# Decoupled text and image-prompt cross-attention as a hand-synchronised two-block kernel: key/value setup, then a five-engine pipeline over 512-query groups

A Trainium2 kernel in raw Bass, reviewed for correctness before it was run.

## The reference

~~~python
import numpy as np
import jax
import jax.numpy as jnp
def _softmax(x, axis=-1):
    return jax.nn.softmax(x, axis=axis)
def _gelu(x):
    return jax.nn.gelu(x, approximate=True)
def _silu(x):
    return jax.nn.silu(x)
def _sigmoid(x):
    return jax.nn.sigmoid(x)
def _layernorm(x, axis=-1, eps=1e-05):
    m = jnp.mean(x, axis=axis, keepdims=True)
    v = jnp.var(x, axis=axis, keepdims=True)
    return (x - m) / jnp.sqrt(v + eps)
def _scatter_add(tgt, idx, src, axis=0):
    return tgt.at[idx].add(src)
def _segment_sum(src, seg, n):
    return jax.ops.segment_sum(src, seg, n)
kernel_name = 'mk_xattn_seq_d1_seqx_r2_f6096f'
def setup_inputs(seed: int=0):
    np.random.seed(seed)
    _w = jnp.asarray
    def _rec_inputs():
        import jax
        import jax.numpy as jnp
        _rk = jax.random.key(seed)
        x = -0.000296 + 1 * jax.random.normal(jax.random.fold_in(_rk, 1), (8, 1024, 640), jnp.float32)
        _lenS = 1024 - jax.random.randint(jax.random.fold_in(_rk, 7), (8,), 0, max(1, 1024 // 4) + 1, jnp.int32)
        _lenS2 = 64 - jax.random.randint(jax.random.fold_in(_rk, 8), (8,), 0, max(1, 64 // 4) + 1, jnp.int32)
        _ctx_2048P = jax.random.normal(jax.random.fold_in(_rk, 11), (8, 16, 1024), jnp.float32)
        _ctx_2048c = jax.random.dirichlet(jax.random.fold_in(_rk, 511), 0.3 * jnp.ones((16,), jnp.float32), (8, 64))
        _ctx_2048t = jnp.einsum('bsk,bkd->bsd', _ctx_2048c, _ctx_2048P)
        _ctx_2048t = _ctx_2048t * jax.lax.rsqrt(jnp.mean(jnp.square(_ctx_2048t)) + 1e-12) * 0.953939
        ctx_2048 = 0.00118529 + 0.99962 * (_ctx_2048t + 0.3 * jax.random.normal(jax.random.fold_in(_rk, 611), (8, 64, 1024), jnp.float32))
        fside_Bx4x4_0 = jax.random.uniform(jax.random.fold_in(_rk, 12), (8, 4, 4), jnp.float32, 0.0, 0.981965)
        return (x, ctx_2048, fside_Bx4x4_0)
    x, ctx_2048, fside_Bx4x4_0 = _rec_inputs()
    def _L0_xattn_setup():
        import jax, jax.numpy as jnp
        import numpy as np
        HEADS = 20
        NUM_IP_TOKENS = 4
        NUM_DUMMY_TOKENS = 4
        IP_SCALE = 1.0
        ASPECT_RATIO = 1.0
        NEG = -10000.0
        def _grid_hw(seq_len, aspect_ratio):
            width = int((seq_len / aspect_ratio) ** 0.5)
            height = seq_len // width
            while width * height != seq_len:
                if width * height < seq_len:
                    width += 1
                else:
                    width -= 1
                height = seq_len // width
            return (height, width)
        def _sdpa(q, k, v, mask=None):
            dh = q.shape[-1]
            scores = jnp.einsum('bhqd,bhkd->bhqk', q, k) / jnp.sqrt(jnp.asarray(dh, q.dtype))
            if mask is not None:
                scores = scores + mask
            probs = jax.nn.softmax(scores, axis=-1)
            return jnp.einsum('bhqk,bhkd->bhqd', probs, v)
        def _split_heads(x, heads):
            b, l, d = x.shape
            return x.reshape(b, l, heads, d // heads).transpose(0, 2, 1, 3)
        def _merge_heads(x):
            b, h, l, dh = x.shape
            return x.transpose(0, 2, 1, 3).reshape(b, l, h * dh)
        def _ip_mask(bbox, batch_size, seq_len, dtype):
            M = bbox.shape[1]
            height, width = _grid_hw(seq_len, ASPECT_RATIO)
            x = jnp.linspace(0.0, 1.0, width, dtype=dtype)
            y = jnp.linspace(0.0, 1.0, height, dtype=dtype)
            yg, xg = jnp.meshgrid(y, x, indexing='ij')
            xg = xg.reshape(-1)
            yg = yg.reshape(-1)
            x1, y1, x2, y2 = (bbox[..., 0:1], bbox[..., 1:2], bbox[..., 2:3], bbox[..., 3:4])
            inside = (xg >= x1) & (xg <= x2) & (yg >= y1) & (yg <= y2)
            ip_mask = jnp.where(inside, 0.0, NEG).astype(dtype)
            ip_mask = jnp.transpose(ip_mask, (0, 2, 1))[:, None]
            ip_mask = jnp.repeat(ip_mask, NUM_IP_TOKENS // M, axis=-1)
            dummy = jnp.where(jnp.any(inside, axis=1), NEG, 0.0).astype(dtype)
            dummy = jnp.repeat(dummy[:, None, :, None], NUM_DUMMY_TOKENS, axis=-1)
            return jnp.concatenate([dummy, ip_mask], axis=-1)
        key = jax.random.key(seed)
        ks = jax.random.split(key, 12)
        B, S, D, C = (4, 2048, 640, 1024)
        text_len, M = (77, 4)
        hidden_states = jax.random.normal(ks[0], (B, S, D), jnp.float32)
        encoder_hidden_states = jax.random.normal(ks[1], (B, text_len + NUM_IP_TOKENS + NUM_DUMMY_TOKENS, C), jnp.float32)
        p1 = jax.random.uniform(ks[2], (B, M, 2), jnp.float32)
        p2 = jax.random.uniform(ks[3], (B, M, 2), jnp.float32)
        bbox = jnp.concatenate([jnp.minimum(p1, p2), jnp.maximum(p1, p2)], axis=-1)
        s = 0.02
        w_q = jax.random.normal(ks[4], (D, D), jnp.float32) * s
        w_k = jax.random.normal(ks[5], (C, D), jnp.float32) * s
        w_v = jax.random.normal(ks[6], (C, D), jnp.float32) * s
        w_k_ip = jax.random.normal(ks[7], (C, D), jnp.float32) * s
        w_v_ip = jax.random.normal(ks[8], (C, D), jnp.float32) * s
        w_out = jax.random.normal(ks[9], (D, D), jnp.float32) * s
        b_out = jnp.zeros((D,), jnp.float32)
        return {'hidden_states': hidden_states, 'encoder_hidden_states': encoder_hidden_states, 'bbox': bbox, 'w_q': w_q, 'w_k': w_k, 'w_v': w_v, 'w_k_ip': w_k_ip, 'w_v_ip': w_v_ip, 'w_out': w_out, 'b_out': b_out}
    _L0_xattn_all = _L0_xattn_setup()
    _L0_xattn_in = {k: v for k, v in _L0_xattn_all.items() if k in ('w_q', 'w_k', 'w_v', 'w_k_ip', 'w_v_ip', 'w_out', 'b_out')}
    del _L0_xattn_all
    return {'x': x, 'ctx_2048': ctx_2048, 'fside_Bx4x4_0': fside_Bx4x4_0, 'L0_xattn_w_q': _L0_xattn_in['w_q'], 'L0_xattn_w_k': _L0_xattn_in['w_k'], 'L0_xattn_w_v': _L0_xattn_in['w_v'], 'L0_xattn_w_k_ip': _L0_xattn_in['w_k_ip'], 'L0_xattn_w_v_ip': _L0_xattn_in['w_v_ip'], 'L0_xattn_w_out': _L0_xattn_in['w_out'], 'L0_xattn_b_out': _L0_xattn_in['b_out']}
def reference(x, ctx_2048, fside_Bx4x4_0, L0_xattn_w_q, L0_xattn_w_k, L0_xattn_w_v, L0_xattn_w_k_ip, L0_xattn_w_v_ip, L0_xattn_w_out, L0_xattn_b_out):
    import jax
    import jax.numpy as jnp
    def _L0_xattn_ref(hidden_states, encoder_hidden_states, bbox, w_q, w_k, w_v, w_k_ip, w_v_ip, w_out, b_out):
        import jax, jax.numpy as jnp
        import numpy as np
        HEADS = 20
        NUM_IP_TOKENS = 4
        NUM_DUMMY_TOKENS = 4
        IP_SCALE = 1.0
        ASPECT_RATIO = 1.0
        NEG = -10000.0
        def _grid_hw(seq_len, aspect_ratio):
            width = int((seq_len / aspect_ratio) ** 0.5)
            height = seq_len // width
            while width * height != seq_len:
                if width * height < seq_len:
                    width += 1
                else:
                    width -= 1
                height = seq_len // width
            return (height, width)
        def _sdpa(q, k, v, mask=None):
            dh = q.shape[-1]
            scores = jnp.einsum('bhqd,bhkd->bhqk', q, k) / jnp.sqrt(jnp.asarray(dh, q.dtype))
            if mask is not None:
                scores = scores + mask
            probs = jax.nn.softmax(scores, axis=-1)
            return jnp.einsum('bhqk,bhkd->bhqd', probs, v)
        def _split_heads(x, heads):
            b, l, d = x.shape
            return x.reshape(b, l, heads, d // heads).transpose(0, 2, 1, 3)
        def _merge_heads(x):
            b, h, l, dh = x.shape
            return x.transpose(0, 2, 1, 3).reshape(b, l, h * dh)
        def _ip_mask(bbox, batch_size, seq_len, dtype):
            M = bbox.shape[1]
            height, width = _grid_hw(seq_len, ASPECT_RATIO)
            x = jnp.linspace(0.0, 1.0, width, dtype=dtype)
            y = jnp.linspace(0.0, 1.0, height, dtype=dtype)
            yg, xg = jnp.meshgrid(y, x, indexing='ij')
            xg = xg.reshape(-1)
            yg = yg.reshape(-1)
            x1, y1, x2, y2 = (bbox[..., 0:1], bbox[..., 1:2], bbox[..., 2:3], bbox[..., 3:4])
            inside = (xg >= x1) & (xg <= x2) & (yg >= y1) & (yg <= y2)
            ip_mask = jnp.where(inside, 0.0, NEG).astype(dtype)
            ip_mask = jnp.transpose(ip_mask, (0, 2, 1))[:, None]
            ip_mask = jnp.repeat(ip_mask, NUM_IP_TOKENS // M, axis=-1)
            dummy = jnp.where(jnp.any(inside, axis=1), NEG, 0.0).astype(dtype)
            dummy = jnp.repeat(dummy[:, None, :, None], NUM_DUMMY_TOKENS, axis=-1)
            return jnp.concatenate([dummy, ip_mask], axis=-1)
        B, S, D = hidden_states.shape
        residual = hidden_states
        end_pos = encoder_hidden_states.shape[1] - (NUM_IP_TOKENS + NUM_DUMMY_TOKENS)
        text = encoder_hidden_states[:, :end_pos]
        ip_h = encoder_hidden_states[:, end_pos:]
        q = _split_heads(hidden_states @ w_q, HEADS)
        k = _split_heads(text @ w_k, HEADS)
        v = _split_heads(text @ w_v, HEADS)
        out_text = _sdpa(q, k, v)
        out_text = _merge_heads(out_text)
        mask_ip = _ip_mask(bbox, B, S, hidden_states.dtype)
        k_ip = _split_heads(ip_h @ w_k_ip, HEADS)
        v_ip = _split_heads(ip_h @ w_v_ip, HEADS)
        out_ip = _merge_heads(_sdpa(q, k_ip, v_ip, mask=mask_ip))
        out = out_text + IP_SCALE * out_ip
        out = out @ w_out + b_out
        out = out + residual
        return out
    x = _L0_xattn_ref(x, ctx_2048, fside_Bx4x4_0, L0_xattn_w_q, L0_xattn_w_k, L0_xattn_w_v, L0_xattn_w_k_ip, L0_xattn_w_v_ip, L0_xattn_w_out, L0_xattn_b_out)
    return x
_drawn_inputs = setup_inputs
def setup_inputs(seed=0):
    import zlib
    import numpy as np
    out = dict(_drawn_inputs(seed))
    spreads = {'L0_xattn_b_out': (0.0, 0.1)}
    factors = {'L0_xattn_w_k': 2.785}
    for name, (base, spread) in spreads.items():
        noise = np.random.default_rng([zlib.crc32(name.encode()), seed]).standard_normal(out[name].shape)
        drawn = base * np.exp(spread * noise) if base else spread * noise
        out[name] = jnp.asarray(drawn.astype(out[name].dtype))
    for name, factor in factors.items():
        out[name] = (out[name] * factor).astype(out[name].dtype)
    return out
~~~

## The kernel

A first version; none has passed the check yet.

The kernel computes the whole attention layer in raw engine streams with explicit semaphores. A first block splits the weights and context into float32r high and low parts, builds scaled keys, values and the box mask, and parks keys and values in DRAM scratch. A second block runs 16 groups of 512 queries. In it the next group's x transposes and Q projection, the current softmax and PV, and the previous group's output projection overlap, and every product is three float32r matmuls for near-fp32 accuracy. Text and IP keys share one 64-column score block with separate maxima and sums, so a single PV product adds the two attentions.

~~~python
from contextlib import ExitStack
import concourse.bass as bass
from concourse import mybir
F32 = mybir.dt.float32
F32R = mybir.dt.float32r
ACT = mybir.ActivationFunctionType
ALU = mybir.AluOpType
AX = mybir.AxisListType
P = 128
HEADS, DH = 20, 32
NIP = 8
BOXES = 4
NEG = -10000.0
GRID = 32
GQ = 512
GT = GQ // P
RING = 4
def attention_kernel(nc, x, ctx, bbox, w_q, w_k, w_v, w_k_ip, w_v_ip, w_out, b_out, grid_x, grid_y, out):
    B, S, D = x.shape
    KEYS, C = ctx.shape[1:]
    NTEXT = KEYS - NIP
    KD, KC = D // P, C // P
    NG = B * S // GQ
    GPB = S // GQ
    TPB = S // P
    HPT = P // DH
    PAIRS = HEADS // 2
    CW = HPT * KEYS
    SW = HEADS * KEYS
    UNITS = GT * SW // 512
    HALF = D // 2
    PB = 2 * NTEXT
    NPB = B // 2
    TT, TI = B * NTEXT, B * NIP
    SCALE = float(DH) ** -0.5
    x_g = x.rearrange("b (h t p) d -> (b h) p t d", t=GT, p=P)
    out_t = out.rearrange("b (h t p) d -> (b h) t p d", t=GT, p=P)
    k_scratch = nc.dram_tensor("k_scratch", (P, B, KD * KEYS), F32).ap()
    v_scratch = nc.dram_tensor("v_scratch", (B, KEYS, D), F32).ap()
    whole = ExitStack()
    with whole:
        def sb(name, shape, dt=F32, stack=whole):
            return stack.enter_context(nc.sbuf_tensor(name, shape, dt))
        def sem(name):
            return whole.enter_context(nc.semaphore(name))
        bank = [whole.enter_context(nc.psum_tensor(f"bank{i}", [P, 512], F32)) for i in range(8)]
        ident = sb("ident", [P, P])
        wq_hi, wq_lo = sb("wq_hi", [P, KD, D], F32R), sb("wq_lo", [P, KD, D], F32R)
        wo_hi, wo_lo = sb("wo_hi", [P, KD, D], F32R), sb("wo_lo", [P, KD, D], F32R)
        xin = sb("xin", [P, 2, GT, D])
        mask = sb("mask", [P, B * TPB, NIP])
        bias = sb("bias", [P, D])
        x_loaded = [sem("x_loaded0"), sem("x_loaded1")]
        small_loaded = sem("small_loaded")
        ident_zeroed, ident_made = sem("ident_zeroed"), sem("ident_made")
        setup = ExitStack()
        with setup:
            ctx_text = sb("ctx_text", [PB, NPB, C], F32, setup)
            ctx_ip = sb("ctx_ip", [TI, C], F32, setup)
            ctxT_hi = sb("ctxT_hi", [P, KC, TT + TI], F32R, setup)
            ctxT_lo = sb("ctxT_lo", [P, KC, TT + TI], F32R, setup)
            w_raw = sb("w_raw", [P, RING, D], F32, setup)
            w_hi = sb("w_hi", [P, RING, D], F32R, setup)
            w_lo = sb("w_lo", [P, RING, D], F32R, setup)
            k_all = sb("k_all", [P, B, KD, KEYS], F32, setup)
            k_ip = sb("k_ip", [P, D], F32, setup)
            v_text = sb("v_text", [PB, NPB, D], F32, setup)
            v_ip = sb("v_ip", [P, D], F32, setup)
            boxes = sb("boxes", [P, B * BOXES, 4], F32, setup)
            gx, gy = sb("gx", [P, 1], F32, setup), sb("gy", [P, TPB], F32, setup)
            in_x = sb("inside_x", [P, 2, B * BOXES], F32, setup)
            in_y = sb("inside_y", [P, 2, B * BOXES, TPB], F32, setup)
            inside = sb("inside", [P, B, BOXES, TPB], F32, setup)
            any_in = sb("any_in", [P, B, TPB], F32, setup)
            chunks = [(w, k) for w in (w_v, w_k, w_k_ip, w_v_ip) for k in range(KC)]
            KV_CHUNKS = len(chunks)
            chunks += [(w, k) for w in (w_q, w_out) for k in range(KD)]
            V0, K0, KI0, VI0 = (i * KC for i in range(4))
            WQ0, WO0 = KV_CHUNKS, KV_CHUNKS + KD
            def split_dst(c):
                if c < WQ0:
                    return w_hi[:, c % RING, :], w_lo[:, c % RING, :]
                if c < WO0:
                    return wq_hi[:, c - WQ0, :], wq_lo[:, c - WQ0, :]
                return wo_hi[:, c - WO0, :], wo_lo[:, c - WO0, :]
            ctx_loaded = sem("ctx_loaded")
            w_loaded = [sem(f"w_loaded{i}") for i in range(RING)]
            w_hi_done, w_lo_done, w_used = sem("w_hi_done"), sem("w_lo_done"), sem("w_used")
            ctxT_ready, ctxT_hi_done, ctxT_lo_done = sem("ctxT_ready"), sem("ctxT_hi_done"), sem("ctxT_lo_done")
            v_text_ready, k_text_ready = sem("v_text_ready"), sem("k_text_ready")
            k_ip_ready, v_ip_ready, k_ipT_ready = sem("k_ip_ready"), sem("v_ip_ready"), sem("k_ipT_ready")
            v_text_act, v_text_dve = sem("v_text_act"), sem("v_text_dve")
            k_text_act, k_text_dve = sem("k_text_act"), sem("k_text_dve")
            k_ip_act, k_ip_dve = sem("k_ip_act"), sem("k_ip_dve")
            v_ip_act, v_ip_dve, k_ipT_act = sem("v_ip_act"), sem("v_ip_dve"), sem("k_ipT_act")
            mask_step, scratch_stored = sem("mask_step"), sem("scratch_stored")
            with nc.Block() as block:
                @block.sync
                def _(sp):
                    pairs = ctx.rearrange("(i j) k c -> j k i c", j=2)
                    for j in range(2):
                        sp.dma_start(ctx_text[j * NTEXT:(j + 1) * NTEXT, :, :], pairs[j, 0:NTEXT, :, :]).then_inc(ctx_loaded, 16)
                    for b in range(B):
                        sp.dma_start(ctx_ip[b * NIP:(b + 1) * NIP, :], ctx[b, NTEXT:KEYS, :]).then_inc(ctx_loaded, 16)
                    for c, (w, k) in enumerate(chunks):
                        if c >= RING:
                            sp.wait_ge(w_lo_done, c - RING + 1)
                        sp.dma_start(w_raw[:, c % RING, :], w[k * P:(k + 1) * P, :]).then_inc(w_loaded[c % RING], 16)
                    v_pairs = v_scratch.rearrange("(i j) k d -> j k i d", j=2)
                    sp.wait_ge(v_text_act, NPB)
                    sp.wait_ge(v_text_dve, NPB)
                    for j in range(2):
                        sp.dma_start(v_pairs[j, 0:NTEXT, :, :], v_text[j * NTEXT:(j + 1) * NTEXT, :, :]).then_inc(scratch_stored, 16)
                    sp.wait_ge(v_ip_act, 1)
                    sp.wait_ge(v_ip_dve, 1)
                    for b in range(B):
                        sp.dma_start(v_scratch[b, NTEXT:KEYS, :], v_ip[P - TI + b * NIP:P - TI + (b + 1) * NIP, :]).then_inc(scratch_stored, 16)
                    sp.wait_ge(k_text_act, (KD + 1) // 2)
                    sp.wait_ge(k_text_dve, KD // 2)
                    sp.wait_ge(k_ipT_act, 2)
                    sp.dma_start(k_scratch.rearrange("p b n -> p (b n)"), k_all[:].rearrange("p b m k -> p (b m k)")).then_inc(scratch_stored, 16)
                    sp.wait_ge(scratch_stored, 16 * (3 + B))
                @block.gpsimd
                def _(pool):
                    nc.gpsimd.memset(ident[:], 0.0).then_inc(ident_zeroed, 1)
                    pool.wait_ge(ident_zeroed, 1)
                    nc.gpsimd.affine_select(out=ident[:], in_=ident[:], compare_op=ALU.not_equal, fill=1.0, base=0,
                                            pattern=[[-1, P]], channel_multiplier=1).then_inc(ident_made, 1)
                    for c in range(len(chunks)):
                        hi, lo = split_dst(c)
                        pool.wait_ge(w_hi_done, c + 1)
                        nc.gpsimd.tensor_tensor(lo, w_raw[:, c % RING, :], hi.bitcast(F32), ALU.subtract).then_inc(w_lo_done, 1)
                @block.scalar
                def _(act):
                    for u in range(2):
                        act.dma_start(xin[:, u, :, :], x_g[u]).then_inc(x_loaded[u], 16)
                    act.dma_start(bias[:], b_out.rearrange("(o d) -> o d", o=1).broadcast_to([P, D])).then_inc(small_loaded, 16)
                    act.dma_start(boxes[:].rearrange("p n f -> p (n f)"),
                                  bbox.rearrange("(o b) m f -> o (b m f)", o=1).broadcast_to([P, B * BOXES * 4])).then_inc(small_loaded, 16)
                    act.dma_start(gx[:], grid_x).then_inc(small_loaded, 16)
                    act.dma_start(gy[:], grid_y).then_inc(small_loaded, 16)
                    def round_chunk(c):
                        act.wait_ge(w_loaded[c % RING], 16 * (c // RING + 1))
                        if RING <= c < WQ0:
                            w, k = divmod(c - RING, KC)
                            if k == KC - 1:
                                act.wait_ge(*((v_text_ready, 2 * NPB), (k_text_ready, KD), (k_ip_ready, 2))[w])
                            else:
                                act.wait_ge(w_used, w * (KC - 1) + k + 1)
                        nc.scalar.activation(split_dst(c)[0], w_raw[:, c % RING, :], ACT.Copy).then_inc(w_hi_done, 1)
                    for k in range(KC):
                        act.wait_ge(ctxT_ready, k + 1)
                        nc.scalar.activation(ctxT_hi[:, k, :], bank[k][:], ACT.Copy).then_inc(ctxT_hi_done, 1)
                    for c in range(V0, K0 + RING):
                        round_chunk(c)
                    for i in range(NPB):
                        act.wait_ge(v_text_ready, 2 * i + 1)
                        nc.scalar.activation(v_text[:, i, 0:HALF], bank[2 * i][0:PB, 0:HALF], ACT.Copy).then_inc(v_text_act, 1)
                    for c in range(K0 + RING, KI0 + RING):
                        round_chunk(c)
                    for m in range(0, KD, 2):
                        act.wait_ge(k_text_ready, m + 1)
                        nc.scalar.activation(k_all[:, :, m, 0:NTEXT], bank[m][:, 0:TT].rearrange("p (b k) -> p b k", b=B),
                                             ACT.Copy, scale=SCALE).then_inc(k_text_act, 1)
                    for c in range(KI0 + RING, VI0 + RING):
                        round_chunk(c)
                    act.wait_ge(k_ip_ready, 1)
                    nc.scalar.activation(k_ip[:, 0:HALF], bank[5][:, 0:HALF], ACT.Copy).then_inc(k_ip_act, 1)
                    for c in range(VI0 + RING, len(chunks)):
                        round_chunk(c)
                    act.wait_ge(v_ip_ready, 1)
                    nc.scalar.activation(v_ip[:, 0:HALF], bank[7][:, 0:HALF], ACT.Copy).then_inc(v_ip_act, 1)
                    for n, (m0, m1) in enumerate(((0, KD - 1), (KD - 1, KD))):
                        act.wait_ge(k_ipT_ready, n + 1)
                        nc.scalar.activation(
                            k_all[:, :, m0:m1, NTEXT:KEYS].rearrange("p b m k -> p m b k"),
                            bank[1 + n][:, 0:(m1 - m0) * P].rearrange("p (m n) -> p m n", n=P)[:, :, P - TI:P].rearrange("p m (b k) -> p m b k", b=B),
                            ACT.Copy, scale=SCALE).then_inc(k_ipT_act, 1)
                @block.vector
                def _(dve):
                    for k in range(KC):
                        dve.wait_ge(ctxT_hi_done, k + 1)
                        nc.vector.tensor_tensor(ctxT_lo[:, k, :], bank[k][:], ctxT_hi[:, k, :].bitcast(F32), ALU.subtract).then_inc(ctxT_lo_done, 1)
                    steps = [0]
                    def step(ins):
                        ins.then_inc(mask_step, 1)
                        steps[0] += 1
                        dve.wait_ge(mask_step, steps[0])
                    def edge(f, cols=None):
                        e = boxes[:, :, f]
                        return e if cols is None else e.unsqueeze(2).broadcast_to([P, B * BOXES, cols])
                    dve.wait_ge(small_loaded, 64)
                    y_all = gy[:].unsqueeze(1).broadcast_to([P, B * BOXES, TPB])
                    nc.vector.tensor_scalar(in_x[:, 0, :], edge(0), gx[:, 0:1], None, ALU.is_le)
                    nc.vector.tensor_scalar(in_x[:, 1, :], edge(2), gx[:, 0:1], None, ALU.is_ge)
                    nc.vector.tensor_tensor(in_y[:, 0, :, :], y_all, edge(1, TPB), ALU.is_ge)
                    step(nc.vector.tensor_tensor(in_y[:, 1, :, :], y_all, edge(3, TPB), ALU.is_le))
                    step(nc.vector.tensor_tensor(in_x[:, 0, :], in_x[:, 0, :], in_x[:, 1, :], ALU.mult))
                    step(nc.vector.tensor_tensor(in_y[:, 0, :, :], in_y[:, 0, :, :], in_y[:, 1, :, :], ALU.mult))
                    ins_all = inside[:].rearrange("p b m t -> p (b m) t")
                    step(nc.vector.tensor_tensor(ins_all, in_y[:, 0, :, :], in_x[:, 0, :].unsqueeze(2).broadcast_to([P, B * BOXES, TPB]), ALU.mult))
                    step(nc.vector.tensor_reduce(any_in[:], inside[:].rearrange("p b m t -> p b t m"), AX.X, ALU.max))
                    mask_b = mask[:].rearrange("p (b t) k -> p b t k", b=B)
                    for n in range(BOXES):
                        nc.vector.tensor_scalar(mask_b[:, :, :, n], any_in[:], NEG, None, ALU.mult)
                        last = nc.vector.tensor_scalar(mask_b[:, :, :, BOXES + n], inside[:, :, n, :], 1.0, -NEG, ALU.subtract, ALU.mult)
                    step(last)
                    for i in range(NPB):
                        dve.wait_ge(v_text_ready, 2 * i + 2)
                        nc.vector.tensor_copy(v_text[:, i, HALF:D], bank[2 * i + 1][0:PB, 0:HALF]).then_inc(v_text_dve, 1)
                    for m in range(1, KD, 2):
                        dve.wait_ge(k_text_ready, m + 1)
                        nc.vector.tensor_scalar(k_all[:, :, m, 0:NTEXT], bank[m][:, 0:TT].rearrange("p (b k) -> p b k", b=B),
                                                SCALE, None, ALU.mult).then_inc(k_text_dve, 1)
                    dve.wait_ge(k_ip_ready, 2)
                    nc.vector.tensor_copy(k_ip[:, HALF:D], bank[6][:, 0:HALF]).then_inc(k_ip_dve, 1)
                    dve.wait_ge(v_ip_ready, 2)
                    nc.vector.tensor_copy(v_ip[:, HALF:D], bank[0][:, 0:HALF]).then_inc(v_ip_dve, 1)
                @block.tensor
                def _(pe):
                    pe.wait_ge(ident_made, 1)
                    pe.wait_ge(ctx_loaded, 16 * (2 + B))
                    for k in range(KC):
                        cols = slice(k * P, (k + 1) * P)
                        for i in range(NPB):
                            nc.tensor.transpose(bank[k][:, i * PB:(i + 1) * PB], ctx_text[:, i, cols], ident[0:PB, 0:PB])
                        nc.tensor.transpose(bank[k][:, TT:TT + TI], ctx_ip[:, cols], ident[0:TI, 0:TI]).then_inc(ctxT_ready, 1)
                    def three(dst, a_hi, a_lo, b_hi, b_lo, first, last):
                        nc.tensor.matmul(dst, a_hi, b_hi, start=first, stop=False)
                        nc.tensor.matmul(dst, a_hi, b_lo, start=False, stop=False)
                        return nc.tensor.matmul(dst, a_lo, b_hi, start=False, stop=last)
                    def tokens_times_w(c, toks, h, dst, first, last):
                        k, s, cols = c % KC, c % RING, slice(h * HALF, (h + 1) * HALF)
                        return three(dst, ctxT_hi[:, k, toks], ctxT_lo[:, k, toks], w_hi[:, s, cols], w_lo[:, s, cols], first, last)
                    pe.wait_ge(ctxT_lo_done, KC)
                    for k in range(KC):
                        pe.wait_ge(w_lo_done, V0 + k + 1)
                        for n in range(2 * NPB):
                            i, h = n // 2, n % 2
                            ins = tokens_times_w(V0 + k, slice(i * PB, (i + 1) * PB), h, bank[n][0:PB, 0:HALF], k == 0, k == KC - 1)
                            if k == KC - 1:
                                ins.then_inc(v_text_ready, 1)
                        if k < KC - 1:
                            ins.then_inc(w_used, 1)
                    for k in range(KC):
                        pe.wait_ge(w_lo_done, K0 + k + 1)
                        s = (K0 + k) % RING
                        for m in range(KD):
                            if k == 0:
                                pe.wait_ge(v_text_dve if m % 2 else v_text_act, m // 2 + 1)
                            rows = slice(m * P, (m + 1) * P)
                            ins = three(bank[m][:, 0:TT], w_hi[:, s, rows], w_lo[:, s, rows], ctxT_hi[:, k, 0:TT], ctxT_lo[:, k, 0:TT],
                                        k == 0, k == KC - 1)
                            if k == KC - 1:
                                ins.then_inc(k_text_ready, 1)
                        if k < KC - 1:
                            ins.then_inc(w_used, 1)
                    ip_toks = slice(TT + TI - P, TT + TI)
                    for k in range(KC):
                        pe.wait_ge(w_lo_done, KI0 + k + 1)
                        for h in range(2):
                            if k == 0:
                                pe.wait_ge(v_text_act if h else v_text_dve, NPB if h else NPB - 1)
                            ins = tokens_times_w(KI0 + k, ip_toks, h, bank[5 + h][:, 0:HALF], k == 0, k == KC - 1)
                            if k == KC - 1:
                                ins.then_inc(k_ip_ready, 1)
                        if k < KC - 1:
                            ins.then_inc(w_used, 1)
                    for k in range(KC):
                        pe.wait_ge(w_lo_done, VI0 + k + 1)
                        for h in range(2):
                            if k == 0:
                                pe.wait_ge(k_text_act if h else v_text_dve, 1 if h else NPB)
                            ins = tokens_times_w(VI0 + k, ip_toks, h, bank[0 if h else 7][:, 0:HALF], k == 0, k == KC - 1)
                            if k == KC - 1:
                                ins.then_inc(v_ip_ready, 1)
                        if k < KC - 1:
                            ins.then_inc(w_used, 1)
                    pe.wait_ge(k_ip_act, 1)
                    pe.wait_ge(k_ip_dve, 1)
                    pe.wait_ge(k_text_dve, 1)
                    pe.wait_ge(k_text_act, 2)
                    for m in range(KD):
                        ins = nc.tensor.transpose(bank[1 + m // (KD - 1)][:, m % (KD - 1) * P:(m % (KD - 1) + 1) * P], k_ip[:, m * P:(m + 1) * P], ident[:])
                        if m >= KD - 2:
                            ins.then_inc(k_ipT_ready, 1)
        res = sb("res", [P, 2, GT, D])
        xT_hi, xT_lo = sb("xT_hi", [P, KD, GQ], F32R), sb("xT_lo", [P, KD, GQ], F32R)
        pT_hi, pT_lo, PT_RING = xT_hi, xT_lo, KD
        qT_hi, qT_lo = sb("qT_hi", [P, KD, GQ], F32R), sb("qT_lo", [P, KD, GQ], F32R)
        prob = sb("prob", [P, GT * SW])
        oT_hi, oT_lo = sb("oT_hi", [P, KD, GQ], F32R), sb("oT_lo", [P, KD, GQ], F32R)
        zero = sb("zero", [P, 1])
        k_raw, v_raw = sb("k_raw", [P, KD, KEYS]), sb("v_raw", [P, D])
        k_hi, k_lo = sb("k_hi", [P, KD, HPT, KEYS], F32R), sb("k_lo", [P, KD, HPT, KEYS], F32R)
        v_hi, v_lo = sb("v_hi", [P, PAIRS * P], F32R), sb("v_lo", [P, PAIRS * P], F32R)
        top, total, inv = sb("top", [P, GT, 2, HEADS]), sb("total", [P, GT, 2, HEADS]), sb("inv", [P, GT, 2, HEADS])
        s_bank, t_bank, p_bank, o_bank = bank[0:2], bank[2:4], bank[4:6], bank[6:8]
        k_raw_loaded, v_raw_loaded = sem("k_raw_loaded"), sem("v_raw_loaded")
        kv_zeroed, k_built, v_built, k_hi_built, v_hi_built = (sem(n) for n in ("kv_zeroed", "k_built", "v_built", "k_hi_built", "v_hi_built"))
        score_ready, xT_ready, q_ready, pT_ready, pv_ready, out_ready = (
            sem(n) for n in ("score_ready", "xT_ready", "q_ready", "pT_ready", "pv_ready", "out_ready"))
        score_copied, xT_hi_done, q_hi_done, pT_hi_done, pv_hi_done, exp_done = (
            sem(n) for n in ("score_copied", "xT_hi_done", "q_hi_done", "pT_hi_done", "pv_hi_done", "exp_done"))
        xT_lo_done, q_lo_done, pT_lo_done, pv_lo_done, max_done, sum_done, inv_done, out_done = (
            sem(n) for n in ("xT_lo_done", "q_lo_done", "pT_lo_done", "pv_lo_done", "max_done", "sum_done", "inv_done", "out_done"))
        mask_added, max_subbed, prob_done, res_done = (sem(n) for n in ("mask_added", "max_subbed", "prob_done", "res_done"))
        stored = [sem("stored0"), sem("stored1")]
        def wait(eng, s, value):
            if not (isinstance(value, int) and value <= 0):
                eng.wait_ge(s, value)
        def units_for_tile(t):
            return -(-(t + 1) * SW // 512)
        def tile(t):
            return prob[:, t * SW:(t + 1) * SW].rearrange("p (h k) -> p h k", k=KEYS)
        SPANS = ((0, NTEXT), (NTEXT, KEYS))
        with nc.Block() as block:
            @block.sync
            def _(sp):
                def load_k(b):
                    wait(sp, k_built, HPT * b)
                    sp.dma_start(k_raw[:].rearrange("p m k -> p (m k)"), k_scratch[:, b, :]).then_inc(k_raw_loaded, 16)
                def load_v(b):
                    wait(sp, v_built, 4 * b)
                    for h in range(2):
                        sp.dma_start(v_raw[h * KEYS:(h + 1) * KEYS, :], v_scratch[b]).then_inc(v_raw_loaded, 16)
                def load_x(g, u):
                    sp.wait_ge(xT_ready, KD * (g + 1))
                    sp.wait_ge(res_done, g + 1)
                    sp.dma_start(xin[:, u, :, :], x_g[g + 2]).then_inc(x_loaded[u], 16)
                def store(g, u, t):
                    sp.wait_ge(out_done, 2 * GT * g + 2 * (t + 1))
                    sp.dma_start(out_t[g, t], res[:, u, t, :]).then_inc(stored[u], 16)
                def group(g, u, b, stores, loads_x, loads_kv):
                    if loads_kv and u == 0:
                        load_k(b + 1)
                    if loads_kv and u == 1:
                        load_v(b + 1)
                    if stores:
                        store(g - 1, 1 - u, 0)
                        store(g - 1, 1 - u, 1)
                    if loads_x:
                        load_x(g, u)
                    if stores:
                        store(g - 1, 1 - u, 2)
                        store(g - 1, 1 - u, 3)
                load_k(0)
                load_v(0)
                group(0, 0, 0, False, True, True)
                with sp.Fori(0, B - 2) as i:
                    group(2 * i + 1, 1, i, True, True, True)
                    group(2 * i + 2, 0, i + 1, True, True, True)
                group(NG - 3, 1, B - 2, True, True, True)
                group(NG - 2, 0, B - 1, True, False, False)
                group(NG - 1, 1, B - 1, True, False, False)
                for t in range(GT):
                    store(NG - 1, 1, t)
                for u in range(2):
                    sp.wait_ge(stored[u], 16 * GT * NG // 2)
            @block.gpsimd
            def _(pool):
                def build_k(b):
                    pool.wait_ge(k_raw_loaded, 16 * (b + 1))
                    wait(pool, score_ready, UNITS * GPB * b)
                    for j in range(HPT):
                        rows = slice(j * DH, (j + 1) * DH)
                        nc.gpsimd.tensor_tensor(k_hi[rows, :, j, :], k_raw[rows, :, :], zero[rows, :].unsqueeze(2).broadcast_to([DH, KD, KEYS]), ALU.add).then_inc(k_hi_built, 1)
                    pool.wait_ge(k_hi_built, HPT * (b + 1))
                    for j in range(HPT):
                        rows = slice(j * DH, (j + 1) * DH)
                        nc.gpsimd.tensor_tensor(k_lo[rows, :, j, :], k_raw[rows, :, :], k_hi[rows, :, j, :].bitcast(F32), ALU.subtract).then_inc(k_built, 1)
                    pool.wait_ge(k_built, HPT * (b + 1))
                def v_cols(v, j):
                    half = v[j * KEYS:(j + 1) * KEYS, :].rearrange("p (m c) -> p m c", c=2 * P)
                    return [half[:, :, i * (P + P // 2) + j * DH:i * (P + P // 2) + (j + 1) * DH] for i in range(2)]
                def v_src(j):
                    half = v_raw[j * KEYS:(j + 1) * KEYS, :].rearrange("p (m c) -> p m c", c=P)
                    return [half[:, :, i * P // 2 + j * DH:i * P // 2 + (j + 1) * DH] for i in range(2)]
                def build_v(b, g):
                    pool.wait_ge(v_raw_loaded, 32 * (b + 1))
                    wait(pool, pv_ready, KD * g)
                    for j in range(2):
                        for dst, src in zip(v_cols(v_hi, j), v_src(j)):
                            nc.gpsimd.tensor_tensor(dst, src, zero[j * KEYS:(j + 1) * KEYS, :].unsqueeze(2).broadcast_to([KEYS, KD, DH]), ALU.add).then_inc(v_hi_built, 1)
                    pool.wait_ge(v_hi_built, 4 * (b + 1))
                    for j in range(2):
                        for dst, src, hi in zip(v_cols(v_lo, j), v_src(j), v_cols(v_hi, j)):
                            nc.gpsimd.tensor_tensor(dst, src, hi.bitcast(F32), ALU.subtract).then_inc(v_built, 1)
                    pool.wait_ge(v_built, 4 * (b + 1))
                def add_mask(g, t):
                    pool.wait_ge(score_copied, UNITS * g + units_for_tile(t))
                    ip = tile(t)[:, :, NTEXT:KEYS]
                    m = mask[:, GT * g + t, :].unsqueeze(1).broadcast_to([P, HEADS, NIP])
                    nc.gpsimd.tensor_tensor(ip, ip, m, ALU.add).then_inc(mask_added, 1)
                def sub_max(g, t):
                    pool.wait_ge(max_done, GT * g + t + 1)
                    for n, (k0, k1) in enumerate(SPANS):
                        s = tile(t)[:, :, k0:k1]
                        m = top[:, t, n, :].unsqueeze(2).broadcast_to([P, HEADS, k1 - k0])
                        ins = nc.gpsimd.tensor_tensor(s, s, m, ALU.subtract)
                    ins.then_inc(max_subbed, 1)
                def normalise(g, t):
                    pool.wait_ge(inv_done, GT * g + t + 1)
                    for n, (k0, k1) in enumerate(SPANS):
                        s = tile(t)[:, :, k0:k1]
                        r = inv[:, t, n, :].unsqueeze(2).broadcast_to([P, HEADS, k1 - k0])
                        ins = nc.gpsimd.tensor_tensor(s, s, r, ALU.mult)
                    ins.then_inc(prob_done, 1)
                def residual(g, u, n):
                    pool.wait_ge(x_loaded[u], 16 * (n + 1))
                    wait(pool, stored[u], 16 * GT * n)
                    nc.gpsimd.tensor_tensor(res[:, u, :, :], xin[:, u, :, :], bias[:].unsqueeze(1).broadcast_to([P, GT, D]), ALU.add).then_inc(res_done, 1)
                def group(g, u, b, builds_v, builds_k):
                    add_mask(g, 0)
                    add_mask(g, 1)
                    sub_max(g, 0)
                    add_mask(g, 2)
                    sub_max(g, 1)
                    add_mask(g, 3)
                    sub_max(g, 2)
                    sub_max(g, 3)
                    if builds_v:
                        pool.wait_ge(max_subbed, GT * (g + 1))
                        build_v(b, g)
                    residual(g, u, b)
                    for t in range(GT):
                        normalise(g, t)
                    if builds_k:
                        pool.wait_ge(prob_done, GT * (g + 1))
                        build_k(b + 1)
                for buf in (k_hi[:].rearrange("p m j k -> p (m j k)"), k_lo[:].rearrange("p m j k -> p (m j k)"), v_hi[:], v_lo[:], zero[:]):
                    nc.gpsimd.memset(buf if buf.dtype == F32 else buf.bitcast(F32), 0.0).then_inc(kv_zeroed, 1)
                pool.wait_ge(kv_zeroed, 5)
                build_k(0)
                build_v(0, 0)
                group(0, 0, 0, False, False)
                with pool.Fori(0, B - 1) as i:
                    group(2 * i + 1, 1, i, False, True)
                    group(2 * i + 2, 0, i + 1, True, False)
                group(NG - 1, 1, B - 1, False, False)
            @block.scalar
            def _(act):
                def hi_part(ready, count, dst, src, done):
                    act.wait_ge(ready, count)
                    nc.scalar.activation(dst, src[:], ACT.Copy).then_inc(done, 1)
                def copy_scores(g, u):
                    act.wait_ge(score_ready, UNITS * g + u + 1)
                    nc.scalar.activation(prob[:, u * 512:(u + 1) * 512], s_bank[u % 2][:], ACT.Copy).then_inc(score_copied, 1)
                def exponentials(g, t):
                    act.wait_ge(max_subbed, GT * g + t + 1)
                    nc.scalar.activation(prob[:, t * SW:(t + 1) * SW], prob[:, t * SW:(t + 1) * SW], ACT.Exp).then_inc(exp_done, 1)
                def xT_part(g, k):
                    hi_part(xT_ready, KD * g + k + 1, xT_hi[:, k, :], t_bank[k % 2], xT_hi_done)
                def q_part(g, m):
                    hi_part(q_ready, KD * g + m + 1, qT_hi[:, m, :], p_bank[m % 2], q_hi_done)
                def pT_part(g, p):
                    hi_part(pT_ready, PAIRS * g + p + 1, pT_hi[:, p % PT_RING, :], t_bank[(p + 1) % 2], pT_hi_done)
                def pv_part(g, m):
                    hi_part(pv_ready, KD * g + m + 1, oT_hi[:, m, :], p_bank[(m + 1) % 2], pv_hi_done)
                def group(g, more):
                    for u in range(UNITS):
                        copy_scores(g, u)
                    exponentials(g, 0)
                    for k in range(KD):
                        if more:
                            xT_part(g + 1, k)
                        if k + 1 < GT:
                            exponentials(g, k + 1)
                    if more:
                        for m in range(KD):
                            q_part(g + 1, m)
                    for p in range(4):
                        pT_part(g, p)
                    for m in range(3):
                        pv_part(g, m)
                        pT_part(g, 2 * m + 4)
                        pT_part(g, 2 * m + 5)
                    pv_part(g, 3)
                    pv_part(g, 4)
                for k in range(KD):
                    xT_part(0, k)
                for m in range(KD):
                    q_part(0, m)
                group(0, True)
                with act.Fori(0, B - 1) as i:
                    group(2 * i + 1, True)
                    group(2 * i + 2, True)
                group(NG - 1, False)
            @block.vector
            def _(dve):
                def lo_part(hi_done, count, dst, src, hi, done):
                    dve.wait_ge(hi_done, count)
                    nc.vector.tensor_tensor(dst, src[:], hi.bitcast(F32), ALU.subtract).then_inc(done, 1)
                def xT_part(g, k):
                    lo_part(xT_hi_done, KD * g + k + 1, xT_lo[:, k, :], t_bank[k % 2], xT_hi[:, k, :], xT_lo_done)
                def q_part(g, m):
                    lo_part(q_hi_done, KD * g + m + 1, qT_lo[:, m, :], p_bank[m % 2], qT_hi[:, m, :], q_lo_done)
                def pT_part(g, p):
                    s = p % PT_RING
                    lo_part(pT_hi_done, PAIRS * g + p + 1, pT_lo[:, s, :], t_bank[(p + 1) % 2], pT_hi[:, s, :], pT_lo_done)
                def pv_part(g, m):
                    lo_part(pv_hi_done, KD * g + m + 1, oT_lo[:, m, :], p_bank[(m + 1) % 2], oT_hi[:, m, :], pv_lo_done)
                def maxima(g, t):
                    dve.wait_ge(mask_added, GT * g + t + 1)
                    for n, (k0, k1) in enumerate(SPANS):
                        ins = nc.vector.tensor_reduce(top[:, t, n, :], tile(t)[:, :, k0:k1], AX.X, ALU.max)
                    ins.then_inc(max_done, 1)
                def sums(g, t):
                    dve.wait_ge(exp_done, GT * g + t + 1)
                    for n, (k0, k1) in enumerate(SPANS):
                        ins = nc.vector.tensor_reduce(total[:, t, n, :], tile(t)[:, :, k0:k1], AX.X, ALU.add)
                        ins.then_inc(sum_done, 1)
                    dve.wait_ge(sum_done, 2 * (GT * g + t + 1))
                    nc.vector.reciprocal(inv[:, t, :, :], total[:, t, :, :]).then_inc(inv_done, 1)
                def output(g, u, j):
                    t, h = j // 2, j % 2
                    r = res[:, u, t, h * HALF:(h + 1) * HALF]
                    if j == 0:
                        dve.wait_ge(res_done, g + 1)
                    dve.wait_ge(out_ready, 2 * GT * g + j + 1)
                    nc.vector.tensor_tensor(r, o_bank[h][:, 0:HALF], r, ALU.add).then_inc(out_done, 1)
                def group(g, u, before, more):
                    for t in range(GT):
                        maxima(g, t)
                    for k in range(KD):
                        if before:
                            output(g - 1, 1 - u, k)
                        if more:
                            xT_part(g + 1, k)
                        if k in (1, 2):
                            sums(g, k - 1)
                    for m in range(KD):
                        if more:
                            q_part(g + 1, m)
                        if m in (0, 1):
                            sums(g, m + 2)
                    pT_part(g, 0)
                    pT_part(g, 1)
                    if before:
                        output(g - 1, 1 - u, 5)
                    pT_part(g, 2)
                    pT_part(g, 3)
                    if before:
                        output(g - 1, 1 - u, 6)
                        output(g - 1, 1 - u, 7)
                    for m in range(3):
                        pv_part(g, m)
                        pT_part(g, 2 * m + 4)
                        pT_part(g, 2 * m + 5)
                    pv_part(g, 3)
                    pv_part(g, 4)
                for k in range(KD):
                    xT_part(0, k)
                for m in range(KD):
                    q_part(0, m)
                group(0, 0, False, True)
                with dve.Fori(0, B - 1) as i:
                    group(2 * i + 1, 1, True, True)
                    group(2 * i + 2, 0, True, True)
                group(NG - 1, 1, True, False)
                for j in range(2 * GT):
                    output(NG - 1, 1, j)
            @block.tensor
            def _(pe):
                def three(dst, a_hi, a_lo, b_hi, b_lo, first, last):
                    nc.tensor.matmul(dst, a_hi, b_hi, start=first, stop=False)
                    nc.tensor.matmul(dst, a_hi, b_lo, start=False, stop=False)
                    return nc.tensor.matmul(dst, a_lo, b_hi, start=False, stop=last)
                def score_unit(g, u, b, new_batch):
                    wait(pe, score_copied, UNITS * g + u - 1)
                    if u == 0 and new_batch:
                        pe.wait_ge(k_built, HPT * (b + 1))
                    for half in range(2):
                        t, m = divmod(2 * u + half, KD)
                        if t == 0:
                            pe.wait_ge(q_lo_done, KD * g + m + 1)
                        q_cols = slice(t * P, (t + 1) * P)
                        flat = [k[:, m, :, :].rearrange("p j k -> p (j k)") for k in (k_hi, k_lo)]
                        ins = three(s_bank[u % 2][:, half * CW:(half + 1) * CW], qT_hi[:, m, q_cols], qT_lo[:, m, q_cols], *flat, True, True)
                    ins.then_inc(score_ready, 1)
                def x_transpose(g, u, n, k):
                    if k == 0:
                        pe.wait_ge(x_loaded[u], 16 * (n + 1))
                    if k < 2:
                        wait(pe, pT_lo_done, PAIRS * (g - 1))
                    else:
                        pe.wait_ge(xT_lo_done, KD * g + k - 1)
                    for t in range(GT):
                        ins = nc.tensor.transpose(t_bank[k % 2][:, t * P:(t + 1) * P], xin[:, u, t, k * P:(k + 1) * P], ident[:])
                    ins.then_inc(xT_ready, 1)
                def q_tile(g, m):
                    if m < 2:
                        wait(pe, pv_lo_done, KD * (g - 1))
                    else:
                        pe.wait_ge(q_lo_done, KD * g + m - 1)
                    cols = slice(m * P, (m + 1) * P)
                    for k in range(KD):
                        if m == 0:
                            pe.wait_ge(xT_lo_done, KD * g + k + 1)
                        ins = three(p_bank[m % 2][:], wq_hi[:, k, cols], wq_lo[:, k, cols], xT_hi[:, k, :], xT_lo[:, k, :], k == 0, k == KD - 1)
                    ins.then_inc(q_ready, 1)
                def p_transpose(g, p, more):
                    if p < 2:
                        wait(pe, xT_lo_done, KD * (g + 2) if more else KD * (g + 1))
                        if not more:
                            pe.wait_ge(pT_lo_done, PAIRS * g)
                    else:
                        pe.wait_ge(pT_lo_done, PAIRS * g + p - 1)
                    for t in range(GT):
                        if p == 0:
                            pe.wait_ge(prob_done, GT * g + t + 1)
                        src = prob[:, t * SW + p * P:t * SW + (p + 1) * P]
                        ins = nc.tensor.transpose(t_bank[(p + 1) % 2][:, t * P:(t + 1) * P], src, ident[:])
                    ins.then_inc(pT_ready, 1)
                def pv_tile(g, m, b, new_batch, more):
                    if m == 0 and new_batch:
                        pe.wait_ge(v_built, 4 * (b + 1))
                    if m < 2:
                        pe.wait_ge(q_lo_done, KD * (g + 2) if more else KD * (g + 1))
                        if not more:
                            pe.wait_ge(pv_lo_done, KD * g)
                    else:
                        pe.wait_ge(pv_lo_done, KD * g + m - 1)
                    pe.wait_ge(pT_lo_done, PAIRS * g + 2 * m + 2)
                    for i in range(2):
                        p = 2 * m + i
                        s, cols = p % PT_RING, slice(p * P, (p + 1) * P)
                        ins = three(p_bank[(m + 1) % 2][:], v_hi[:, cols], v_lo[:, cols], pT_hi[:, s, :], pT_lo[:, s, :], i == 0, i == 1)
                    ins.then_inc(pv_ready, 1)
                def out_half(g, j):
                    t, h = j // 2, j % 2
                    if j == 0:
                        pe.wait_ge(pv_lo_done, KD * (g + 1))
                    wait(pe, out_done, 2 * GT * g + max(j - 1, 0))
                    rows, cols = slice(t * P, (t + 1) * P), slice(h * HALF, (h + 1) * HALF)
                    for k in range(KD):
                        ins = three(o_bank[h][:, 0:HALF], oT_hi[:, k, rows], oT_lo[:, k, rows], wo_hi[:, k, cols], wo_lo[:, k, cols], k == 0, k == KD - 1)
                    ins.then_inc(out_ready, 1)
                def group(g, u, b, new_batch, n_next, before, more):
                    for n in range(UNITS):
                        score_unit(g, n, b, new_batch)
                    for k in range(KD):
                        if before:
                            out_half(g - 1, k)
                        if more:
                            x_transpose(g + 1, 1 - u, n_next, k)
                    if more:
                        for m in range(KD):
                            q_tile(g + 1, m)
                    p_transpose(g, 0, more)
                    p_transpose(g, 1, more)
                    if before:
                        out_half(g - 1, 5)
                    p_transpose(g, 2, more)
                    p_transpose(g, 3, more)
                    if before:
                        out_half(g - 1, 6)
                        out_half(g - 1, 7)
                    for m in range(3):
                        pv_tile(g, m, b, new_batch, more)
                        p_transpose(g, 2 * m + 4, more)
                        p_transpose(g, 2 * m + 5, more)
                    pv_tile(g, 3, b, new_batch, more)
                    pv_tile(g, 4, b, new_batch, more)
                for k in range(KD):
                    x_transpose(0, 0, 0, k)
                for m in range(KD):
                    q_tile(0, m)
                group(0, 0, 0, True, 0, False, True)
                with pe.Fori(0, B - 1) as i:
                    group(2 * i + 1, 1, i, False, i + 1, True, True)
                    group(2 * i + 2, 0, i + 1, True, i + 1, True, True)
                group(NG - 1, 1, B - 1, False, B, True, False)
                for j in range(2 * GT):
                    out_half(NG - 1, j)
_INS = ["x", "ctx_2048", "fside_Bx4x4_0", "L0_xattn_w_q", "L0_xattn_w_k", "L0_xattn_w_v", "L0_xattn_w_k_ip",
        "L0_xattn_w_v_ip", "L0_xattn_w_out", "L0_xattn_b_out"]
def kernel(**inputs):
    import numpy as np
    import concourse.bacc as bacc
    from concourse.bass_utils import run_bass_kernel_spmd
    nc = bacc.Bacc("TRN2", target_bir_lowering=False, num_devices=1)
    arrays, args = {}, []
    for name in _INS:
        a = np.ascontiguousarray(inputs[name])
        arrays[f"in_{name}"] = a
        args.append(nc.dram_tensor(f"in_{name}", a.shape, mybir.dt.from_np(a.dtype), kind="ExternalInput").ap())
    seq = inputs["x"].shape[1]
    line = np.arange(GRID, dtype=np.float32) * np.float32(1.0 / (GRID - 1))
    n = np.arange(seq).reshape(seq // P, P).T
    for name, g in (("grid_x", line[n[:, 0:1] % GRID]), ("grid_y", line[n // GRID])):
        g = np.ascontiguousarray(g)
        arrays[name] = g
        args.append(nc.dram_tensor(name, g.shape, F32, kind="ExternalInput").ap())
    shape = tuple(inputs["x"].shape)
    args.append(nc.dram_tensor("out", shape, F32, kind="ExternalOutput").ap())
    attention_kernel(nc, *args)
    r = run_bass_kernel_spmd(nc, [arrays], core_ids=[0])
    return r.results[0]["out"]
~~~

## The check

The check is the build for the chip, then a run in the instruction-level simulator with its race detector on. The run must end, and the outputs must be finite and agree with the reference within bounds. The ways it can end:

A. it passes
B. a data race: two accesses to the same memory (SBUF, PSUM or DRAM) that nothing orders, a PSUM bank conflict among them
C. a semaphore race: a wait that different increments can meet, or an increment or clear that is not ordered with a wait and can change what the wait sees
D. deadlock or hang: instructions wait on each other for ever, whether the build finds the cycle, the simulator stops, or the run times out
E. NaN or inf turns up in an output or on the way
F. wrong values: finite, but they differ from the reference by more than the check allows
G. a read of memory that was never written or still holds another tile's data, or an access out of bounds
H. the build refuses the kernel: no space, an operand or instruction that the hardware rules do not allow, or a check of the builder such as low-precision accumulation
I. the chip stops the program with an error

## The review, before the run

**Space.** Persistent tensors take 76,800 B per partition. Setup adds about 113,700 and the main phase about 128,650. The peak is about 205,450 B, under the roughly 208 KiB that the Trainium skill's SBUF page leaves usable. All eight PSUM banks are named, and every matmul output is at most 512 fp32 columns.

**Setup ring.** There are 42 chunks over 4 slots. `sp.wait_ge(w_lo_done, c - RING + 1)` frees `w_raw`. For `w_hi`/`w_lo`, `w_used` counts 7 per matrix and the eighth use is covered by `v_text_ready` 8, `k_text_ready` 5 or `k_ip_ready` 2. Chunk 31 gives w=3, k=3, so the three-entry tuple is never overrun. ACT copies `v_text` before chunk 12, which needs PE in the K phase, so there is no cycle.

**Setup banks.** K tiles wait for the matching V reader (`m // 2 + 1`). Bank 5 waits for DVE 3, bank 6 for ACT 4, bank 7 for DVE 4 and bank 0 for `k_text_act` 1. The IP transposes into banks 1 and 2 wait for both K readers. `scratch_stored` counts 2+8+1 = 3+B. The last four `wo_lo` writes, and reuse of setup addresses, rest on the barrier between the Blocks.

**Score and probability buffer.** Unit u waits `UNITS * g + u - 1`, which is the copy two units back. Mask thresholds are 3, 5, 8 and 10 units. Each tile goes ACT, pool, DVE, pool, ACT, DVE, pool, PE, with a semaphore at each handover. The next group's copy follows `score_ready`, which PE issues after all of its `prob` transposes.

**xT/pT alias.** `pT_hi, pT_lo, PT_RING = xT_hi, xT_lo, KD`. `q_tile(g+1)` precedes `p_transpose(g)` on PE. Slot 0 is rewritten by p=5 after `pv_tile` 0, slots 2 and 3 by p=7 and 8 after `pv_tile` 1, and slot 4 by p=9 after `pv_tile` 2. `x_transpose` waits for `PAIRS*(g-1)` low parts and PE issues it after `pv_tile` 4 of group g-2, and ACT and DVE write xT only behind its `xT_ready`, so the alias is safe in both directions.

**t_bank, p_bank, o_bank.** Each rewrite waits for the DVE low part two tiles back, and DVE itself waits for ACT. The switches between x and p, and between q and pv, wait for full counts. `out_half` j waits `8g + j - 1`.

**Batch turnover.** `build_k` waits for 20 scores per batch and `build_v` for `KD * g` PV tiles. Each increments 4 per batch, matching PE's waits. The SP loop runs i = 0..5 and then group 13 is written out, so the last loads are K 7, V 7 and x 15.

**Residual and stores.** `load_x` waits for both readers, `xT_ready` and `res_done`. `residual` waits for `16*GT*n` on `stored[u]`, which is the full total, so no partial DMA count is trusted. The final value 512 matches 8 groups of 4 stores.

**Deadlock.** One steady group was walked on all five engines. DVE's `sums(g,3)` follows `q_part` 1, which needs nothing from pool after `sub_max(g,3)`. `out_half` 6 and 7 need outputs 4 and 5, both issued earlier on DVE. No cycle was found.

**Indices.** Pair offsets `i*192 + j*32` place heads 4m+2i+j correctly. The IP rows are 64..127 of `k_ip` and `v_ip`. Mask order is dummy then boxes, and `GT*g + t` equals 8b+4h+t. SCALE is applied to both key kinds.

**Accumulation.** The two halves of a score bank are separate complete groups. The second start clears written-bits, not data, as the skill's PSUM page states. PV starts only on i==0.

**Numerics.** Each span subtracts its own maximum. At least one IP key is always unmasked, so no sum is zero. Off-diagonal `k_hi` and `v_hi` are zeroed once and never dirtied.

**Least trusted.** The float32r operands: `buf.bitcast(F32)` memsets feed float32r matmuls, and pool writes float32r through `tensor_tensor`. A builder strict about the producer's dtype could refuse either. Next is reliance on in-order completion where only the last of several instructions increments.

A 58%, B 9%, C 3%, D 5%, E 1%, F 6%, G 2%, H 15%, I 1%

Forecast: A

## The result

The version passed the check.

## Why

The check passed: the build, the simulator run with its race detector, and the comparison all succeeded. No earlier try and no run with a part left out is shown. The ordering below is therefore read from the code, and each slip is "not run".

**Shared xT/pT storage.** `pT_hi, pT_lo, PT_RING = xT_hi, xT_lo, KD` gives five slots to ten probability transposes. Slot 0 holds p=0 and then p=5. PE issues `pv_tile(g, m, ...)` before `p_transpose(g, 2 * m + 4, more)` and `p_transpose(g, 2 * m + 5, more)`, so `pv_tile` 0 has read slots 0 and 1 before p=5 is ready. ACT writes a slot only after `pT_ready`, and DVE only after `pT_hi_done`. Likewise p=7 follows `pv_tile` 1, and p=8 and p=9 follow `pv_tile` 2. Swapping the two steps in the PE, ACT and DVE streams alike would leave nothing to order the write of p=5 into slot 0 after `pv_tile` 0's read. Swapped on PE alone, ACT's `pv_part(g, m)` would still come before its `pT_part(g, 2 * m + 5)` and hold the write back.

**PSUM between ACT and DVE.** Both read each bank of `t_bank` and `p_bank`, but `lo_part` waits for `hi_done` first, so they never read it together. PE rewrites the bank after the low part two tiles back, for example `pe.wait_ge(pT_lo_done, PAIRS * g + p - 1)`. Waiting on the high-part semaphore instead would let PE write under DVE's subtraction.

**Score banks.** With KEYS = 64, `UNITS` is 4 * 1280 / 512 = 10. The wait `UNITS * g + u - 1` requires the copy of unit u-2, the last user of that bank. Ten is even, so the parity carries across groups. One less would let PE overwrite a bank still being copied. The two 256-column halves are complete groups in turn, so the second start clears nothing that is still accumulating.

**Setup ring.** `w_used` counts seven per matrix. The eighth reuse in each of the first three is covered by `v_text_ready` 8, `k_text_ready` 5 or `k_ip_ready` 2. The last ring chunk, 31, gives w=3, k=3 and a wait for 25, which PE reaches at k=3 of the fourth matrix. Had the formula used `KC` in place of `KC - 1`, chunk 12 would wait for 8 + 1 = 9, PE's use of chunk 9, instead of 8, its use of chunk 8: a release one use later than needed, which PE reaches without chunk 12.

**DMA counts.** `x_loaded` and `stored` are split by buffer, and every wait is for the full total issued so far on that semaphore, such as `16 * GT * n`. A shared `stored` semaphore could let partial counts of one buffer's stores stand in for the other's.

**Batch change.** `build_k` waits for 20 score units per batch and `build_v` for `KD * g` PV tiles. PE waits for `HPT * (b + 1)` and `4 * (b + 1)`. SP's loop and tail load K and V through batch 7 and x through group 15.

**Numbers.** Each span subtracts its own maximum, so each sum holds a term exp(0) and cannot be zero. Keys of both kinds carry `SCALE`. The zeros in `k_hi`, `k_lo`, `v_hi` and `v_lo` are set once, and the builders write only their own blocks.

**Not settled.** The result does not say how close the outputs lie to the bound, or which waits are redundant. The `max_subbed` wait before `build_v` is one whose need is not shown. It also does not show how the builder treats `float32r` producers in general, only that these were accepted.

## On a chip

A simulator pass leaves open the arithmetic of the chip: the Trainium skill's page on ScalarE gives up to 165 ULP measured error for `exp` over inputs in [1,2), while the inputs here are at most 0, and nothing shown measures the float32r split on silicon. It also leaves open completion timing where only the last of several instructions carries the increment, as in `sub_max`; no chip run is shown.

## The review in hindsight

The forecast of A was right. The deciding step was closing each reuse with a number: the alias slots 0, 2, 3 and 4 against `pv_tile` 0 to 2, the unit count of 10 against `UNITS * g + u - 1`, the ring's 7-plus-1 release, and the trip count of SP's shorter loop with group 13 written out. Those are places where a one-off slip could hide, and all of them agree with the code.

The largest remaining doubt, 15% on H, was the float32r operands: memsets through `buf.bitcast(F32)` and pool writes through `tensor_tensor`. The build accepted both.

One reason was weaker than stated. "At least one IP key is always unmasked, so no sum is zero" is true but not what keeps the sum nonzero. The review's sentence before it, that each span subtracts its own maximum, gives the real reason: that leaves a term of exp(0), so even a fully masked span would sum to at least 1.

Two places were left on trust rather than on a quoted line: the barrier between the two Blocks, on which the reuse of setup addresses rests, and in-order completion behind a single increment. The simulator's race detector passed both; the review gave no line for either.

## What to carry to other kernels

When two tensors share storage in a hand-synchronised pipeline, write out the slot number of every write and find the last reader of the old contents in program order before the event that releases the writer. For a ring released by a counter that skips some uses, compute the wait at the seams, such as the last chunk of each matrix and the last chunk of all. Per the Trainium skill's DMA page, several DMAs in flight on one semaphore are only safe to wait for at a count that covers all of them, so give each buffer its own semaphore and check that every wait is the full total.
